# A change to a kernel

A Trainium2 kernel in Tile for eight cores. Each change is traced through the code before it is run; then its result is given, and at the end why.

## The inputs

From the reference program:

~~~python
kernel_name = 'mk_adaln_d1_jaxref_r8_e7967e'
~~~

The reference program's inputs, by name, type and shape, before any split over the cores:

~~~text
L0_attn_x: bfloat16 [4, 512, 256]
L0_attn_W_K: bfloat16 [16, 128, 256]
L0_attn_W_Q: bfloat16 [16, 128, 256]
L0_attn_W_V: bfloat16 [16, 128, 256]
L0_attn_W_O: bfloat16 [256, 2048]
L0_ffn_down_w: bfloat16 [256, 128]
L0_ffn_down_b: bfloat16 [128]
L0_ffn_up_w: bfloat16 [128, 256]
L0_ffn_up_b: bfloat16 [256]
L0_ffn_router_w: bfloat16 [256, 8]
L0_ffn_router_b: bfloat16 [8]
L0_ffn_shared_w1: bfloat16 [128, 128]
L0_ffn_shared_b1: bfloat16 [128]
L0_ffn_shared_w2: bfloat16 [128, 128]
L0_ffn_shared_b2: bfloat16 [128]
L0_ffn_core_w: bfloat16 [256, 256]
L0_ffn_core_b: bfloat16 [256]
L0_ffn_e0_w1: bfloat16 [128, 128]
L0_ffn_e0_b1: bfloat16 [128]
L0_ffn_e0_w2: bfloat16 [128, 128]
L0_ffn_e0_b2: bfloat16 [128]
L0_ffn_e1_w1: bfloat16 [128, 256]
L0_ffn_e1_b1: bfloat16 [256]
L0_ffn_e1_w2: bfloat16 [256, 128]
L0_ffn_e1_b2: bfloat16 [128]
L0_ffn_e2_w1: bfloat16 [128, 384]
L0_ffn_e2_b1: bfloat16 [384]
L0_ffn_e2_w2: bfloat16 [384, 128]
L0_ffn_e2_b2: bfloat16 [128]
L0_ffn_e3_w1: bfloat16 [128, 512]
L0_ffn_e3_b1: bfloat16 [512]
L0_ffn_e3_w2: bfloat16 [512, 128]
L0_ffn_e3_b2: bfloat16 [128]
L0_ffn_e4_w1: bfloat16 [128, 128]
L0_ffn_e4_b1: bfloat16 [128]
L0_ffn_e4_w2: bfloat16 [128, 128]
L0_ffn_e4_b2: bfloat16 [128]
L0_ffn_e5_w1: bfloat16 [128, 256]
L0_ffn_e5_b1: bfloat16 [256]
L0_ffn_e5_w2: bfloat16 [256, 128]
L0_ffn_e5_b2: bfloat16 [128]
L0_ffn_e6_w1: bfloat16 [128, 384]
L0_ffn_e6_b1: bfloat16 [384]
L0_ffn_e6_w2: bfloat16 [384, 128]
L0_ffn_e6_b2: bfloat16 [128]
L0_ffn_e7_w1: bfloat16 [128, 512]
L0_ffn_e7_b1: bfloat16 [512]
L0_ffn_e7_w2: bfloat16 [512, 128]
L0_ffn_e7_b2: bfloat16 [128]
L0_c: bfloat16 [4, 256]
L0_wmod: bfloat16 [256, 1536]
~~~

## The kernel

This version passes the check below. Parts that the changes do not touch are left out, as marked.

~~~python
import math
from contextlib import ExitStack
import concourse.bass as bass
from concourse import mybir
from concourse.kernels.custom_comms.operand import DstId, remote_transfer
from concourse.libnrt import (
    PhysicalAddress,
    get_dma_mask_from_physical,
    logical_to_physical_core_id,
)
BF = mybir.dt.bfloat16
F32 = mybir.dt.float32
F16 = mybir.dt.float16
ACTF = mybir.ActivationFunctionType
ALU = mybir.AluOpType
POOL = mybir.EngineType.Pool
GUARD_ENGINES = (mybir.EngineType.PE, mybir.EngineType.Activation, mybir.EngineType.DVE, mybir.EngineType.Pool)
# ... lines 18 to 20 left out
NH = 8
SCALE = 1.0 / math.sqrt(128.0)
LN_EPS = 1e-05
# ... lines 24 to 33 left out
def _phys(arm, rank):
    base = arm.logical - arm.logical % 8
    return logical_to_physical_core_id(base + rank, arm.node_id_4, trn_type="TRN2")
def _transfer(arm, dst_rank, src, dst, sem):
# ... lines 38 to 40 left out
    return bin(mask).count("1"), remote_transfer(
# ... lines 42 to 45 left out
        dst=dst,
    )
def kernel(tc, ins, outs):
    nc = tc.nc
    out = outs[0]
    I = {k[3:]: v for k, v in ins.items()}
    with ExitStack() as es:
        sb = es.enter_context(tc.tile_pool(name="sb", bufs=1))
        wk = es.enter_context(tc.tile_pool(name="wk", bufs=2))
        wk4 = es.enter_context(tc.tile_pool(name="wk4", bufs=4))
        wk3 = es.enter_context(tc.tile_pool(name="wk3", bufs=3))
        psc = es.enter_context(tc.tile_pool(name="psc", bufs=4, space=bass.MemoryType.PSUM))
        psz = es.enter_context(tc.tile_pool(name="psz", bufs=2, space=bass.MemoryType.PSUM))
        psg = es.enter_context(tc.tile_pool(name="psg", bufs=2, space=bass.MemoryType.PSUM))
        def sc_tile(dt=F32):
            return psc.tile([128, 512 if dt == F32 else 1024], dt, tag="sc", name="sc")
        def z_tile(dt=F32):
            return psz.tile([128, 512], dt, tag="z", name="z")
# ... lines 64 to 69 stand in the diff
        cT = sb.tile([128, 2], BF, name="cT")
        wmod = sb.tile([128, 2, 1536], BF, name="wmod")
        wm = I["wmod"].rearrange("(k p) j -> p k j", p=128)
        for k in range(2):
# ... lines 74 to 105 stand in the diff
                shared_outs=[recv[0][:], recv[1][:], gat[0][:], gat[1][:]],
# ... lines 107 to 138 stand in the diff
                for k in range(2):
                    nc.tensor.matmul(
                        mp[:, i : i + 1],
                        lhsT=wmod[:, k, first + i * 128 : first + (i + 1) * 128],
                        rhs=scb[:, k : k + 1],
                        start=(k == 0),
                        stop=(k == 1),
                    )
            nc.vector.tensor_copy(mcol[:, dst : dst + 2], mp[:, 0:2])
            nc.vector.tensor_scalar(mcol[:, dst + 2 : dst + 4], mp[:, 2:4], 1.0, None, ALU.add)
        wT = {w: sb.tile([128, 2, NH, 128], BF, name=f"wT{w}") for w in "QKV"}
        def vcopy(o, i):
            nc.vector.tensor_copy(o, i)
        def acopy(o, i):
            nc.scalar.copy(o, i)
        def transpose_w(w, h0, tp, copy):
            tv = tp.rearrange("p (c h q) -> p c h q", c=2, h=4)
            for c in range(2):
                for j in range(4):
                    nc.tensor.transpose(tv[:, c, j, :], wnat[w][:, h0 + j, c * 128 : (c + 1) * 128], ident[:])
# ... lines 159 to 166 stand in the diff
            halves = pair(kind)
            for i, w in enumerate("QK"):
                for c in range(2):
                    nc.tensor.matmul(
                        halves[i], lhsT=wT[w][:, c, h, :], rhs=hT[:, c, :], start=(c == 0), stop=(c == 1)
                    )
                (acopy, vcopy)[i](qkT[:, h, i, :], halves[i])
        def project_v(t, kind):
            halves = pair(kind)
            for hg in range(2):
                for c in range(2):
                    nc.tensor.matmul(
                        halves[hg],
                        lhsT=hT[:, c, t * 128 : (t + 1) * 128],
                        rhs=wT["V"][:, c, hg * 4 : hg * 4 + 4, :],
                        start=(c == 0),
                        stop=(c == 1),
                    )
                (acopy, vcopy)[hg](
                    V[:, t, hg * 4 : hg * 4 + 4, 0:128], halves[hg].rearrange("p (b q) -> p b q", q=128)
                )
        def clamp_bc(first, name):
            gp = g_tile()
            for k in range(2):
                nc.tensor.matmul(
# ... lines 192 to 204 stand in the diff
            tp = g_tile(BF)
            tv = tp[:].rearrange("p (h d) -> p h d", h=4)
            for j in range(4):
                for c in range(2):
                    f0 = (hg * 4 + j) * 128
                    nc.tensor.transpose(tv[:, j, c * 128 : (c + 1) * 128], wO[:, c, f0 : f0 + 128], ident[:])
            nc.vector.tensor_tensor(
# ... lines 212 to 219 stand in the diff
            for t in range(4):
                for c in range(2):
# ... lines 222 to 227 stand in the diff
                )
            transpose_w("Q", 4, sc_tile(BF)[:], acopy)
            transpose_w("K", 4, sc_tile(BF)[:], vcopy)
            project_qk(0, "z")
            project_qk(1, "sc")
            project_qk(2, "sc")
            transpose_w("V", 0, g_tile(BF)[:], acopy)
            project_qk(3, "z")
# ... lines 236 to 243 stand in the diff
            transpose_wo(0, ga)
            project_v(1, "z")
            mpz2 = g_tile()
            mod_cols(768, 4, mpz2)
            project_v(2, "sc")
            transpose_wo(1, ga)
            project_v(3, "sc")
        down_w = sb.tile([128, 2, 128], BF, name="down_w")
        nc.sync.dma_start(out=down_w[:], in_=I["ffn_down_w"].rearrange("(c p) l -> p c l", p=128))
        rw = sb.tile([128, 2, 8], BF, name="rw")
        nc.sync.dma_start(out=rw[:], in_=I["ffn_router_w"].rearrange("(c p) l -> p c l", p=128))
        rb = sb.tile([128, 8], BF, name="rb")
        nc.sync.dma_start(
            out=rb[:], in_=I["ffn_router_b"].rearrange("(o e) -> o e", o=1).broadcast_to([128, 8])
# ... lines 258 to 261 left out
        off = [0, 1, 3, 6, 10, 11, 13, 16]
        NCH = 20
        w1 = sb.tile([128, NCH + 1, 128], BF, name="w1")
        w2 = sb.tile([128, NCH + 1, 128], BF, name="w2")
        for e, h in enumerate(HID):
            n = h // 128
            o = off[e]
# ... lines 269 to 271 left out
            nc.sync.dma_start(
                out=w2[:, o : o + n, :], in_=I[f"ffn_e{e}_w2"].rearrange("(n q) l -> q n l", q=128)
            )
        for i, nm in enumerate(("shared_b1", "down_b", "shared_b2")):
            nc.sync.dma_start(
                out=brow[NCH + i : NCH + i + 1, :], in_=I[f"ffn_{nm}"].rearrange("(o p) -> o p", o=1)
            )
        for e, h in enumerate(HID):
            n = h // 128
            nc.sync.dma_start(out=b2[e : e + 1, :], in_=I[f"ffn_e{e}_b2"].rearrange("(o p) -> o p", o=1))
            nc.sync.dma_start(
                out=w1[:, off[e] : off[e] + n, :], in_=I[f"ffn_e{e}_w1"].rearrange("l (n q) -> l n q", q=128)
            )
        nc.sync.dma_start(out=w1[:, NCH, :], in_=I["ffn_shared_w1"][:, :])
        nc.sync.dma_start(out=w2[:, NCH, :], in_=I["ffn_shared_w2"][:, :])
# ... lines 287 to 293 left out
        ones = sb.tile([8, 128], BF, name="ones")
        nc.gpsimd.memset(ones[:], 1.0)
        onec = sb.tile([128, 1], F32, name="onec")
        nc.gpsimd.memset(onec[:], 1.0)
        sel = sb.tile([32, NCH + 1, 128], BF, name="sel")
        nc.gpsimd.memset(sel[:], 1.0)
        nc.gpsimd.affine_select(
            out=sel[:], in_=sel[:], pattern=[[-1, NCH + 1], [0, 128]], compare_op=ALU.is_equal,
            fill=0.0, base=0, channel_multiplier=1,
# ... lines 303 to 306 left out
        rbf = sb.tile([128, 8], F32, name="rbf")
        nc.gpsimd.tensor_tensor(rbf[:], rb[:], costv[:], ALU.add)
        R = [sb.tile([128, NH, 2], F32, name=f"R{p}") for p in range(2)]
        zT = [sb.tile([128, NH, 256], BF, name=f"zT{p}") for p in range(2)]
# ... lines 311 to 314 left out
        def scores(p, g):
            if p == 0:
                for h in (2 * g, 2 * g + 1):
                    s = sc_tile()
# ... lines 319 to 323 left out
                    nc.scalar.activation(pT[:].rearrange("p b q -> p (b q)"), s[:, 0:384], ACTF.Exp, scale=SCALE)
                    nc.gpsimd.affine_select(
                        out=pT[:, 0:3:2, :], in_=pT[:, 0:3:2, :], pattern=[[0, 2], [1, 128]],
                        compare_op=ALU.is_ge, fill=0.0, base=0, channel_multiplier=-1,
                    )
                    ptile[0, h] = pT
            else:
                q = qkT[:, g, 0, :]
                k = qkT[:, g, 1, :]
                s = sc_tile()
                s2 = sc_tile()
# ... lines 335 to 342 left out
                nc.scalar.activation(
                    pT[:, 0:3].rearrange("p b q -> p (b q)"), s[:, 0:384], ACTF.Exp, scale=SCALE
                )
                nc.gpsimd.affine_select(
                    out=pT[:, 0:3:2, :], in_=pT[:, 0:3:2, :], pattern=[[0, 2], [1, 128]],
                    compare_op=ALU.is_ge, fill=0.0, base=0, channel_multiplier=-1,
                )
                nc.scalar.activation(
                    pT[:, 3:7].rearrange("p b q -> p (b q)"), s2[:], ACTF.Exp, scale=SCALE
# ... lines 352 to 354 left out
        def attend(p, h):
            pT = ptile[p, h]
            z = z_tile()
            for t, blocks in enumerate(BLK[p]):
                for i, (j, b) in enumerate(blocks):
                    nc.tensor.matmul(
                        z[:, t * 129 : (t + 1) * 129], lhsT=pT[:, b, :], rhs=V[:, j, h, 0:129],
                        start=(i == 0), stop=(i == len(blocks) - 1),
                    )
            zv = z[:, 0:258].rearrange("p (t q) -> p t q", t=2)
            nc.vector.reciprocal(R[p][:, h, :], zv[:, :, 128])
            if h % 2 == 0:
                znt[p, h // 2] = wk3.tile([128, 2, 2, 128], BF, tag="zn", name="zn")
            nc.vector.tensor_tensor(
                znt[p, h // 2][:, h % 2], zv[:, :, 0:128],
                R[p][:, h, :].unsqueeze(2).broadcast_to([128, 2, 128]), ALU.mult,
            )
        def transpose_z(p, g, copy):
            tp = g_tile(BF)
            tv = tp[:, 0:512].rearrange("p (i t q) -> p i t q", i=2, t=2)
            for i in range(2):
                for t in range(2):
                    nc.tensor.transpose(tv[:, i, t, :], znt[p, g][:, i, t, :], ident[:])
# ... lines 378 to 392 stand in the diff
                    nk = 2 * p + t + 1
                    s = z_tile()
                    n = nk * 128
                    nc.tensor.matmul(
                        s[:, 0:n], lhsT=qkT[:, h, 0, (nk - 1) * 128 : n], rhs=qkT[:, h, 1, 0:n], start=True, stop=True
                    )
                    sf = wk.tile([128, 512], F32, tag="fs", name="fs")
                    vcopy(sf[:, 0:n], s[:, 0:n])
                    nc.gpsimd.affine_select(
                        out=sf[:, n - 128 : n], in_=sf[:, n - 128 : n], pattern=[[-1, 128]],
                        compare_op=ALU.is_ge, fill=-1e30, base=0, channel_multiplier=1,
                    )
                    m = wk.tile([128, 2], F32, tag="fm", name="fm")
                    nc.vector.reduce_max(m[:, 0:1], sf[:, 0:n], axis=mybir.AxisListType.X)
                    nc.vector.tensor_scalar(sf[:, 0:n], sf[:, 0:n], m[:, 0:1], None, ALU.subtract)
                    nc.scalar.activation(sf[:, 0:n], sf[:, 0:n], ACTF.Exp, scale=SCALE)
                    nc.vector.reduce_sum(m[:, 1:2], sf[:, 0:n], axis=mybir.AxisListType.X)
                    nc.vector.reciprocal(m[:, 1:2], m[:, 1:2])
                    pn = wk.tile([128, 512], BF, tag="fp", name="fp")
                    nc.vector.tensor_scalar(pn[:, 0:n], sf[:, 0:n], m[:, 1:2], None, ALU.mult)
                    tp = g_tile(BF)
                    for j in range(nk):
                        nc.tensor.transpose(tp[:, j * 128 : (j + 1) * 128], pn[:, j * 128 : (j + 1) * 128], ident[:])
                    pt = wk.tile([128, 512], BF, tag="ft", name="ft")
                    vcopy(pt[:, 0:n], tp[:, 0:n])
                    z = z_tile()
                    for j in range(nk):
                        nc.tensor.matmul(
                            z[:, 0:128], lhsT=V[:, j, h, 0:128], rhs=pt[:, j * 128 : (j + 1) * 128],
                            start=(j == 0), stop=(j == nk - 1),
# ... lines 423 to 428 stand in the diff
            a = wk.tile([128, 16], F32, tag="ka", name="ka")
            rv = R[p][:].rearrange("p h t -> p (h t)")
            nc.vector.tensor_scalar(a[:], rv, 2.0**-60, None, ALU.is_ge)
            nc.vector.scalar_tensor_tensor(a[:], rv, 2.0**60, a[:], ALU.is_le, ALU.mult)
            ksum[p] = wk.tile([128, 1], F32, tag="kb", name="kb")
            nc.vector.reduce_sum(ksum[p][:], a[:], axis=mybir.AxisListType.X)
        def check_2(p):
            ps = g_tile()
            nc.tensor.matmul(ps[0:1, 0:1], lhsT=ksum[p][:], rhs=onec[:], start=True, stop=True)
            okc[p] = sb.tile([1, 1], mybir.dt.int32, name=f"ok{p}")
            vcopy(okc[p][:], ps[0:1, 0:1])
        def guard(p):
            v = nc.values_load(okc[p][0:1, 0:1], engines=GUARD_ENGINES, min_val=0, max_val=2048)
# ... lines 442 to 444 left out
        def send(p):
            for arm in tc.SwitchCoreId([POOL], n=256):
                me = arm.logical % 8
                oth = 1 - me % 2
                n, tr = _transfer(arm, me ^ 1, at[p][:, oth, :], recv[p][:], cc.sems[p])
                assert n == 16
                cc.remote_dma_fused([tr])
            nc.vector.tensor_tensor(
                xa[p][:], at[p][:, bass.ds(half, 1), :].squeeze(1),
                x_sb[:, bass.ds(half + 2 * p, 1), :].squeeze(1), ALU.add,
            )
        h2T = [sb.tile([128, 2, 128], F16, name=f"h2T{p}") for p in range(2)]
        def tiny(name, n=8, dt=F32):
            return wk.tile([128, n], dt, tag=name, name=name)
        def receive(p):
            cc.wait_inc(cc.sems[p], 16, acquire=[recv[p][:]])
            xf = sb.tile([128, 256], F32, name=f"x1_{p}")
            nc.vector.tensor_tensor(xf[:], xa[p][:], recv[p][:], ALU.add)
            x1[p] = xf
            st = tiny("st", 6)
# ... lines 465 to 473 stand in the diff
            nc.vector.tensor_scalar(h2n[:], xf[:], mv2[:, 0:1], rs[:], ALU.subtract, ALU.mult)
            return h2n
        def norm_t(p, h2n):
            tp = g_tile(F16)
            for c in range(2):
                nc.tensor.transpose(tp[:, c * 128 : (c + 1) * 128], h2n[:, c * 128 : (c + 1) * 128], identh[:])
            for c in range(2):
                nc.vector.tensor_scalar(
                    h2T[p][:, c, :], tp[:, c * 128 : (c + 1) * 128], mcol[:, 6 + c : 7 + c], mcol[:, 4 + c : 5 + c],
                    ALU.mult, ALU.add,
                )
        def route_mm(p):
            dn = g_tile()
            for c in range(2):
                nc.tensor.matmul(dn[:, 0:128], lhsT=down_w[:, c, :], rhs=h2T[p][:, c, :], start=(c == 0), stop=(c == 1))
            for c in range(2):
                nc.tensor.matmul(dn[:, 128:136], lhsT=h2T[p][:, c, :], rhs=rw[:, c, :], start=(c == 0), stop=(c == 1))
            return dn
        def route_act(p, dn):
            gh = tiny("gh", 128, BF)
            nc.scalar.activation(gh[:], dn[:, 0:128], ACTF.Gelu, bias=bcol[:, NCH + 1 : NCH + 2])
            return gh
        def route_1(p, dn):
            lg = tiny("lg")
            nc.vector.tensor_tensor(lg[:], dn[:, 128:136], rbf[:], ALU.add)
            top = tiny("top")
# ... lines 500 to 507 stand in the diff
            mr = tiny("mr")
            nc.vector.match_replace(mr[:], t2[:], lg[:], 3e38)
            msk = tiny("msk")
# ... lines 511 to 518 stand in the diff
            ex = tiny("ex")
            nc.vector.scalar_tensor_tensor(ex[:], th[:], 1.0, den[:], ALU.add, ALU.mult)
            ssum = tiny("ssum", 1)
            nc.vector.reduce_sum(ssum[:], ex[:], axis=mybir.AxisListType.X)
# ... lines 523 to 540 stand in the diff
            )
            return hp_
        def hid_main(c0, hp_, gh):
            for j in range(min(4, NCH + 1 - c0)):
                nc.tensor.matmul(
                    hp_[:, j * 128 : (j + 1) * 128], lhsT=w1[:, c0 + j, :], rhs=gh[:],
                    start=False, stop=True, skip_group_check=True,
                )
        def hid_act(c0, hp_, hid):
            n = min(4, NCH + 1 - c0)
            nc.scalar.activation(
# ... lines 552 to 571 stand in the diff
                gy[:, 4 * i : 4 * i + 4, :], yp[i][:].rearrange("p (e l) -> p e l", e=4),
                gate[:, 4 * i : 4 * i + 4].unsqueeze(2).broadcast_to([128, 4, 128]), ALU.mult,
            )
        def y_shared(hid, gy):
            ys = g_tile()
            nc.tensor.matmul(ys[:, 0:128], lhsT=hid[:, NCH, :], rhs=w2[:, NCH, :], start=True, stop=True)
            nc.scalar.copy(gy[:, 8, :], ys[:, 0:128])
        def core_mm(gx):
            fo = g_tile()
            nc.tensor.matmul(fo[:, 0:256], lhsT=ones[0:1, :], rhs=obg[:], start=True, stop=False)
# ... lines 582 to 590 stand in the diff
            nc.tensor.matmul(fo[:, 0:256], lhsT=yT[:], rhs=upg[:], start=False, stop=True)
            res = sb.tile([128, 256], BF, name=f"res{p}")
            nc.vector.tensor_tensor(res[:], fo[:, 0:256], x1[p][:], ALU.add)
            return res
        def gather(p, res, queues):
            for arm in tc.SwitchCoreId([POOL], n=256):
                me = arm.logical % 8
                n, tr = _transfer(arm, 0, res[:], gat[p][:, me, :], cc.sems[2 + p])
                cc.remote_dma_fused([tr])
                if me == 0:
                    tot = sum(
                        bin(get_dma_mask_from_physical(_phys(arm, r), arm.pa.phys)).count("1") for r in range(8)
                    )
                    cc.wait_inc(cc.sems[2 + p], tot, acquire=[gat[p][:]])
            ov = out[:, :, :].rearrange("b (f h p) d -> p b f h d", f=2, h=2)
            for hh in range(2):
                queues[hh].dma_start(
                    out=ov[:, :, p, hh, :], in_=gat[p][:].rearrange("p (b h) d -> p b h d", h=2)[:, :, hh, :]
                )
        upg = sb.tile([128, 256], BF, name="upg")
        nc.gpsimd.tensor_tensor(upg[:], up_w[:], gb[:], ALU.mult)
        coreg = sb.tile([128, 2, 256], BF, name="coreg")
        for c in range(2):
            nc.gpsimd.tensor_tensor(coreg[:, c, :], core_w[:, c, :], gb[:], ALU.mult)
        ob = sb.tile([1, 256], F32, name="ob")
        nc.gpsimd.tensor_tensor(ob[:], obr[:, 0, :], obr[:, 1, :], ALU.add)
        obg = sb.tile([1, 256], BF, name="obg")
        nc.gpsimd.tensor_tensor(obg[:], ob[:], gb[0:1, :], ALU.mult)
        nc.gpsimd.tensor_scalar(w2[:, NCH, :], w2[:, NCH, :], 0.1, None, ALU.mult)
        bcol = sb.tile([128, 40], F32, name="bcol")
        gb1 = sb.tile([128, NCH], BF, name="gb1")
        dTn = sb.tile([128, 8], BF, name="dTn")
# ... lines 623 to 629 stand in the diff
            nc.tensor.transpose(bp[:, 32:40], b2[:], ident[0:8, 0:8])
            nc.vector.tensor_copy(bcol[:], bp[:, 0:40])
        def const_mm():
            dps = g_tile()
            for e, h in enumerate(HID):
                n = h // 128
                for j in range(n):
                    nc.tensor.matmul(
                        dps[:, e : e + 1], lhsT=w2[:, off[e] + j, :], rhs=gb1[:, off[e] + j : off[e] + j + 1],
                        start=(j == 0), stop=(j == n - 1),
                    )
            nc.vector.tensor_scalar(dTn[:], dps[:, 0:8], -1.0, None, ALU.mult)
            nc.vector.tensor_tensor(csum[:], bcol[:, 32:40], dps[:, 0:8], ALU.add)
# ... lines 643 to 654 stand in the diff
            for g in range(4):
                attend(0, 2 * g)
                attend(0, 2 * g + 1)
                if g < 2:
                    scores(0, g + 2)
# ... lines 660 to 673 stand in the diff
            transpose_z(1, 0, vcopy)
            guard(0)
            send(0)
            attend(1, 3)
            scores(1, 5)
            bias_cols()
            attend(1, 4)
            scores(1, 6)
            transpose_z(1, 1, vcopy)
            attend(1, 5)
# ... lines 684 to 759 stand in the diff
~~~

## The check

Each version is built for the chip and then run in the instruction-level simulator with its race detector on. The run must end, and the outputs must be finite and agree with the reference within bounds. A version can fail by a data race, a semaphore race, a deadlock, NaN or inf, wrong values, a read of memory that it has not written, or a refusal by the build. The simulator fills memory that was never written with NaN and refuses most reads of bytes that still belong to an earlier tile. Tile gives a tile its slot at its first write; tiles of one tag take their slots in the order in which the code first writes them, while other ready work may be reordered; a deadlock over slots is found when the kernel is built.

## Change 1, to the kernel above

~~~diff
--- before.py
+++ after.py
@@ -64,6 +64,7 @@
         def g_tile(dt=F32):
             return psg.tile([128, 512 if dt == F32 else 1024], dt, tag="g", name="g")
         x_sb = sb.tile([128, 4, 256], BF, name="x_sb")
+        E = mybir.EngineType
         xs = I["attn_x"][0].rearrange("(t p) d -> p t d", p=128)
         for t in (0, 2):
             nc.sync.dma_start(out=x_sb[:, t : t + 2], in_=xs[:, t : t + 2])
@@ -74,32 +75,63 @@
             nc.scalar.dma_start(
                 out=cT[:, k : k + 1], in_=I["c"][0:1, k * 128 : (k + 1) * 128].rearrange("o p -> p o")
             )
-        nc.scalar.dma_start(out=wmod[:, :, 0:512], in_=wm[:, :, 0:512])
         wnat = {w: sb.tile([128, NH, 256], BF, name=f"w{w}") for w in "QKV"}
         for h0 in (0, 4):
             for w in "QK":
                 src = I[f"attn_W_{w}"].rearrange("h p d -> p h d")
                 nc.sync.dma_start(out=wnat[w][:, h0 : h0 + 4], in_=src[:, h0 : h0 + 4])
+            if h0 == 0:
+                nc.sync.dma_start(out=wmod[:, :, 0:512], in_=wm[:, :, 0:512])
         nc.sync.dma_start(out=wnat["V"][:], in_=I["attn_W_V"].rearrange("h p d -> p h d"))
+        nc.sync.dma_start(out=wmod[:, :, 512:1536], in_=wm[:, :, 512:1536])
         wO = sb.tile([128, 2, 1024], BF, name="wO")
         nc.sync.dma_start(out=wO[:], in_=I["attn_W_O"].rearrange("(c p) f -> p c f", p=128))
-        nc.sync.dma_start(out=wmod[:, :, 512:1536], in_=wm[:, :, 512:1536])
-        ident = sb.tile([128, 128], BF, name="ident")
-        nc.gpsimd.memset(ident[:], 1.0)
-        nc.gpsimd.affine_select(
-            out=ident[:], in_=ident[:], pattern=[[-1, 128]], compare_op=ALU.is_equal,
-            fill=0.0, base=0, channel_multiplier=1,
-        )
-        mhalf = sb.tile([128, 4], F32, name="mhalf")
-        nc.vector.memset(mhalf[:], -0.5)
-        warm = sb.tile([128, 4], F32, name="warm")
-        nc.scalar.activation(warm[:], mhalf[:], ACTF.Exp)
-        identh = sb.tile([128, 128], F16, name="identh")
-        nc.gpsimd.tensor_copy(identh[:], ident[:])
         recv = [sb.tile([128, 256], BF, name=f"recv{p}") for p in range(2)]
         gat = [sb.tile([128, 8, 256], BF, name=f"gat{p}") for p in range(2)]
-        for p in range(2):
-            nc.vector.memset(gat[p][:], 0.0)
+        ident = sb.tile([128, 128], BF, name="ident")
+        identh = sb.tile([128, 128], F16, name="identh")
+        mhalf = sb.tile([128, 4], F32, name="mhalf")
+        warm = sb.tile([128, 4], F32, name="warm")
+        V = sb.tile([128, 4, NH, 132], BF, name="V")
+        mv = sb.tile([128, 4, 2], F32, name="mv")
+        rstd = sb.tile([128, 4], F32, name="rstd")
+        hn = sb.tile([128, 4, 256], F16, name="hn")
+        cf = sb.tile([128, 2], F32, name="cf")
+        sc_f = sb.tile([128, 2], F32, name="sc_f")
+        scb = sb.tile([128, 2], BF, name="scb")
+        scbc = sb.tile([128, 2, 128], BF, name="scbc")
+        def rstd_of(mv, n, dst):
+            nc.vector.tensor_scalar(dst, mv, LN_EPS, None, ALU.add)
+            nc.gpsimd.tensor_tensor(dst, dst, mhalf[:, 0:n], ALU.pow)
+        with tc.manual_schedule(engines={E.DVE, E.Pool, E.Activation}):
+            nc.vector.memset(mhalf[:], -0.5)
+            nc.gpsimd.memset(ident[:], 1.0)
+            nc.gpsimd.affine_select(
+                out=ident[:], in_=ident[:], pattern=[[-1, 128]], compare_op=ALU.is_equal,
+                fill=0.0, base=0, channel_multiplier=1,
+            )
+            nc.gpsimd.tensor_copy(identh[:], ident[:])
+            nc.gpsimd.memset(V[:, :, :, 128:129], 1.0)
+            nc.scalar.activation(warm[:], mhalf[:], ACTF.Exp)
+            for p in range(2):
+                nc.vector.memset(gat[p][:], 0.0)
+            for t in range(4):
+                st = wk.tile([128, 6], F32, tag="st", name="st")
+                nc.vector.bn_stats(st[:], x_sb[:, t, :])
+                nc.vector.bn_aggr(mv[:, t, :], st[:])
+                if t % 2:
+                    rstd_of(mv[:, t - 1 : t + 1, 1], 2, rstd[:, t - 1 : t + 1])
+            nc.scalar.activation(cf[:], cT[:], ACTF.Exp, scale=-1.0)
+            nc.vector.tensor_scalar(cf[:], cf[:], 1.0, None, ALU.add)
+            nc.vector.reciprocal(cf[:], cf[:])
+            for t in range(4):
+                nc.vector.tensor_scalar(
+                    hn[:, t, :], x_sb[:, t, :], mv[:, t, 0:1], rstd[:, t : t + 1], ALU.subtract, ALU.mult
+                )
+                if t == 1:
+                    nc.vector.tensor_tensor(sc_f[:], cf[:], cT[:], ALU.mult)
+                    nc.vector.tensor_copy(scb[:], sc_f[:])
+            nc.vector.tensor_copy(scbc[:], sc_f[:].unsqueeze(2).broadcast_to([128, 2, 128]))
         cc = es.enter_context(
             tc.collective(
                 replica_groups=[list(range(8))],
@@ -107,32 +139,6 @@
                 sems=4,
             )
         )
-        def rstd_of(mv, n, dst):
-            nc.vector.tensor_scalar(dst, mv, LN_EPS, None, ALU.add)
-            nc.gpsimd.tensor_tensor(dst, dst, mhalf[:, 0:n], ALU.pow)
-        mv = sb.tile([128, 4, 2], F32, name="mv")
-        rstd = sb.tile([128, 4], F32, name="rstd")
-        hn = sb.tile([128, 4, 256], F16, name="hn")
-        for t in range(4):
-            st = wk.tile([128, 6], F32, tag="st", name="st")
-            nc.vector.bn_stats(st[:], x_sb[:, t, :])
-            nc.vector.bn_aggr(mv[:, t, :], st[:])
-            if t % 2:
-                rstd_of(mv[:, t - 1 : t + 1, 1], 2, rstd[:, t - 1 : t + 1])
-        for t in range(4):
-            nc.vector.tensor_scalar(
-                hn[:, t, :], x_sb[:, t, :], mv[:, t, 0:1], rstd[:, t : t + 1], ALU.subtract, ALU.mult
-            )
-        cf = sb.tile([128, 2], F32, name="cf")
-        nc.scalar.activation(cf[:], cT[:], ACTF.Exp, scale=-1.0)
-        nc.vector.tensor_scalar(cf[:], cf[:], 1.0, None, ALU.add)
-        nc.vector.reciprocal(cf[:], cf[:])
-        sc_f = sb.tile([128, 2], F32, name="sc_f")
-        nc.vector.tensor_tensor(sc_f[:], cf[:], cT[:], ALU.mult)
-        scb = sb.tile([128, 2], BF, name="scb")
-        nc.vector.tensor_copy(scb[:], sc_f[:])
-        scbc = sb.tile([128, 2, 128], BF, name="scbc")
-        nc.vector.tensor_copy(scbc[:], sc_f[:].unsqueeze(2).broadcast_to([128, 2, 128]))
         mcol = sb.tile([128, 8], F32, name="mcol")
         def mod_cols(first, dst, mp):
             for i in range(4):
@@ -159,8 +165,6 @@
             copy(wT[w][:, :, h0 : h0 + 4, :], tv)
         hT = sb.tile([128, 2, 512], F16, name="hT")
         qkT = sb.tile([128, NH, 2, 512], BF, name="qkT")
-        V = sb.tile([128, 4, NH, 132], BF, name="V")
-        nc.gpsimd.memset(V[:, :, :, 128:129], 1.0)
         def pair(kind):
             return [sc_tile()[:], sc_tile()[:]] if kind == "sc" else [z_tile()[:], z_tile()[:]]
         def project_qk(h, kind):
@@ -192,13 +196,15 @@
                     gp[:, 0:256], lhsT=scbc[:, k, :], rhs=wmod[:, k, first : first + 256],
                     start=(k == 0), stop=(k == 1),
                 )
+            gs = wk.tile([128, 256], F32, tag="gs", name="gs")
             sgn = wk.tile([128, 256], F32, tag="sgn", name="sgn")
-            mag = wk.tile([128, 256], F32, tag="mag", name="mag")
             g = sb.tile([128, 256], F32, name=name)
-            nc.vector.tensor_scalar(sgn[:], gp[:, 0:256], 0.0, 2.0, ALU.is_ge, ALU.mult)
-            nc.vector.scalar_tensor_tensor(mag[:], sgn[:], -1.0, gp[:, 0:256], ALU.add, ALU.mult)
-            nc.vector.tensor_scalar(mag[:], mag[:], 0.25, None, ALU.max)
-            nc.vector.scalar_tensor_tensor(g[:], sgn[:], -1.0, mag[:], ALU.add, ALU.mult)
+            nc.scalar.copy(gs[:], gp[:, 0:256])
+            nc.gpsimd.tensor_scalar(sgn[:], gs[:], 0.0, 2.0, ALU.is_ge, ALU.mult)
+            nc.gpsimd.tensor_scalar(sgn[:], sgn[:], -1.0, None, ALU.add)
+            nc.gpsimd.tensor_tensor(gs[:], sgn[:], gs[:], ALU.mult)
+            nc.gpsimd.tensor_scalar(gs[:], gs[:], 0.25, None, ALU.max)
+            nc.gpsimd.tensor_tensor(g[:], sgn[:], gs[:], ALU.mult)
             return g
         wOT = sb.tile([128, NH, 256], BF, name="wOT")
         def transpose_wo(hg, ga):
@@ -212,8 +218,6 @@
                 wOT[:, hg * 4 : hg * 4 + 4, :], tv, ga[:].unsqueeze(1).broadcast_to([128, 4, 256]), ALU.mult
             )
         with tc.manual_schedule(engines={mybir.EngineType.PE}):
-            mpz = z_tile()
-            mod_cols(0, 0, mpz)
             transpose_w("Q", 0, sc_tile(BF)[:], acopy)
             transpose_w("K", 0, sc_tile(BF)[:], acopy)
             tph = [g_tile(F16), g_tile(F16)]
@@ -222,6 +226,7 @@
                     nc.tensor.transpose(
                         tph[c][:, t * 128 : (t + 1) * 128], hn[:, t, c * 128 : (c + 1) * 128], identh[:]
                     )
+            mod_cols(0, 0, z_tile())
             for c in range(2):
                 nc.vector.tensor_scalar(
                     hT[:, c, :], tph[c][:, 0:512], mcol[:, 2 + c : 3 + c], mcol[:, c : c + 1], ALU.mult, ALU.add
@@ -236,8 +241,8 @@
             project_qk(4, "sc")
             transpose_w("V", 4, g_tile(BF)[:], vcopy)
             project_qk(5, "sc")
+            ga = clamp_bc(512, "ga")
             project_qk(6, "z")
-            ga = clamp_bc(512, "ga")
             project_qk(7, "sc")
             gb = clamp_bc(1280, "gb")
             project_v(0, "sc")
@@ -378,15 +383,19 @@
             copy(zT[p][:, 2 * g : 2 * g + 2, :], tp[:, 0:512].rearrange("p (i q) -> p i q", i=2))
         x1 = [None, None]
         at = [sb.tile([128, 2, 256], BF, name=f"at{p}") for p in range(2)]
+        def w_o_tile(p, t):
+            ps = g_tile()
+            for h in range(NH):
+                nc.tensor.matmul(
+                    ps[:, 0:256], lhsT=zT[p][:, h, t * 128 : (t + 1) * 128], rhs=wOT[:, h, :],
+                    start=(h == 0), stop=(h == NH - 1),
+                )
+            return ps
+        def w_o_copy(p, t, ps):
+            vcopy(at[p][:, t, :], ps[:, 0:256])
         def w_o(p):
             for t in range(2):
-                ps = g_tile()
-                for h in range(NH):
-                    nc.tensor.matmul(
-                        ps[:, 0:256], lhsT=zT[p][:, h, t * 128 : (t + 1) * 128], rhs=wOT[:, h, :],
-                        start=(h == 0), stop=(h == NH - 1),
-                    )
-                vcopy(at[p][:, t, :], ps[:, 0:256])
+                w_o_copy(p, t, w_o_tile(p, t))
         def exact_attention(p):
             for h in range(NH):
                 for t in range(2):
@@ -423,6 +432,8 @@
                         )
                     vcopy(zT[p][:, h, t * 128 : (t + 1) * 128], z[:, 0:128])
             w_o(p)
+            if p == 1:
+                nc.scalar.activation(warm[:], warm[:], ACTF.Gelu)
         okc = [None, None]
         ksum = [None, None]
         def check_1(p):
@@ -465,9 +476,11 @@
             nc.vector.bn_stats(st[:], xf[:])
             mv2 = tiny("mv2", 2)
             nc.vector.bn_aggr(mv2[:], st[:])
+            return mv2
+        def receive_rs(mv2):
             rs = tiny("rs", 1)
             rstd_of(mv2[:, 1:2], 1, rs[:])
-            return mv2, rs
+            return rs
         def receive_b(p, mv2, rs):
             xf = x1[p]
             h2n = tiny("h2n", 256, F16)
@@ -500,8 +513,6 @@
             nc.vector.max(top[:], lg[:])
             dd = tiny("dd")
             nc.vector.tensor_scalar(dd[:], top[:], top[:, 0:1], None, ALU.subtract)
-            th = tiny("th")
-            nc.scalar.activation(th[:], dd[:], ACTF.Tanh, scale=0.5)
             t2 = tiny("t2")
             nc.vector.memset(t2[:], -3e38)
             nc.vector.tensor_copy(t2[:, 0:2], top[:, 0:2])
@@ -511,8 +522,12 @@
             nc.vector.tensor_scalar(msk[:], mr[:], 3e38, 0.5, ALU.is_equal, ALU.mult)
             sg = tiny("sg")
             nc.vector.tensor_scalar(sg[:], lg[:], top[:, 0:1], 2.0, ALU.is_ge, ALU.mult)
-            return th, msk, sg
-        def route_2(p, th, msk, sg):
+            return dd, msk, sg
+        def route_th(dd):
+            th = tiny("th")
+            nc.scalar.activation(th[:], dd[:], ACTF.Tanh, scale=0.5)
+            return th
+        def route_2(th):
             den = tiny("den")
             nc.vector.tensor_scalar(den[:], th[:], -1.0, 1.0, ALU.mult, ALU.add)
             nc.vector.reciprocal(den[:], den[:])
@@ -523,18 +538,20 @@
             nc.vector.reciprocal(ssum[:], ssum[:])
             dp = tiny("dp", 1)
             nc.vector.scalar_tensor_tensor(dp[:], ex[:, 1:2], -1.0, ssum[:], ALU.add, ALU.mult)
+            return dp
+        def route_tq(dp):
             tq = tiny("tq", 1)
             nc.scalar.activation(tq[:], dp[:], ACTF.Tanh, scale=-0.5)
             return tq
-        def route_3(p, tq, msk, sg):
+        def route_3(tq, msk, sg):
             gt = tiny("gt")
             nc.vector.tensor_scalar(gt[:], sg[:], -1.0, tq[:], ALU.add, ALU.mult)
-            gate = tiny("gate")
+            gate = tiny("gate", 8, F16)
             nc.vector.scalar_tensor_tensor(gate[:], gt[:], 1.0, msk[:], ALU.add, ALU.mult)
             return gate
         def hid_bias(c0):
             m = min(4, NCH + 1 - c0)
-            hp_ = sc_tile()
+            hp_ = z_tile() if c0 >= 16 else sc_tile()
             nc.tensor.matmul(
                 hp_[:, 0 : m * 128], lhsT=brow[:], rhs=sel[:, c0 : c0 + m, :],
                 start=True, stop=False, skip_group_check=True,
@@ -552,20 +569,14 @@
                 hid[:, c0 : c0 + n, :].rearrange("p a b -> p (a b)"), hp_[:, 0 : n * 128], ACTF.Gelu
             )
         def y_start():
-            yp = [z_tile(), z_tile()]
-            for i in range(2):
-                nc.tensor.matmul(
-                    yp[i][:], lhsT=ones[:], rhs=negD[:, 4 * i : 4 * i + 4, :], start=True, stop=False,
-                    skip_group_check=True,
-                )
-            return yp
+            return [z_tile(), z_tile()]
         def y_mm(i, yp, hid):
             for e in range(4 * i, 4 * i + 4):
                 n = HID[e] // 128
                 for j in range(n):
                     nc.tensor.matmul(
                         yp[i][:, (e % 4) * 128 : (e % 4 + 1) * 128], lhsT=hid[:, off[e] + j, :],
-                        rhs=w2[:, off[e] + j, :], start=False, stop=(j == n - 1), skip_group_check=True,
+                        rhs=w2[:, off[e] + j, :], start=(j == 0), stop=(j == n - 1),
                     )
         def y_gate(i, yp, gy, gate):
             nc.vector.tensor_tensor(
@@ -582,9 +593,18 @@
             for c in range(2):
                 nc.tensor.matmul(fo[:, 0:256], lhsT=gx[:, c, :], rhs=coreg[:, c, :], start=False, stop=False)
             return fo
-        def y_sum(tp, gy, es, first, last):
+        def gate_t(gate):
+            tp = g_tile(F16)
+            nc.tensor.transpose(tp[0:8, 0:128], gate[:], identh[:])
+            gT = wk.tile([8, 128], F16, tag="gT", name="gT")
+            nc.vector.tensor_copy(gT[:], tp[0:8, 0:128])
+            return gT
+        def y_sum(tp, gy, gT, es, first, last):
             for e in es:
-                nc.tensor.matmul(tp[:, 0:128], lhsT=gy[:, e, :], rhs=ident[:], start=(e == first), stop=(e == last))
+                if e == 9:
+                    nc.tensor.matmul(tp[:, 0:128], lhsT=negD[:], rhs=gT[:], start=(e == first), stop=(e == last))
+                else:
+                    nc.tensor.matmul(tp[:, 0:128], lhsT=gy[:, e, :], rhs=ident[:], start=(e == first), stop=(e == last))
         def y_up(p, tp, fo):
             yT = tiny("yT", 128, BF)
             nc.vector.tensor_scalar(yT[:], tp[:, 0:128], ct2[:], None, ALU.add)
@@ -623,7 +643,7 @@
         csum = sb.tile([128, 8], F32, name="csum")
         ct = sb.tile([128, 1], F32, name="ct")
         ct2 = sb.tile([128, 1], F32, name="ct2")
-        negD = sb.tile([8, 8, 128], BF, name="negD")
+        negD = sb.tile([8, 128], BF, name="negD")
         def bias_cols():
             bp = g_tile(BF)
             nc.tensor.transpose(bp[:, 0:32], brow[:], ident[0:32, 0:32])
@@ -643,12 +663,9 @@
         def const_finish():
             dp2 = g_tile(BF)
             nc.tensor.transpose(dp2[0:8, 0:128], dTn[:], ident[:])
-            nc.vector.tensor_tensor(
-                negD[:], sel[0:8, 0:8, :], dp2[0:8, 0:128].unsqueeze(1).broadcast_to([8, 8, 128]), ALU.mult
-            )
+            nc.vector.tensor_copy(negD[:], dp2[0:8, 0:128])
             nc.vector.reduce_sum(ct[:], csum[:], axis=mybir.AxisListType.X)
             nc.vector.scalar_tensor_tensor(ct2[:], bcol[:, NCH + 2 : NCH + 3], 0.1, ct[:], ALU.mult, ALU.add)
-        E = mybir.EngineType
         with tc.manual_schedule(engines={E.PE, E.Activation, E.DVE, E.Pool}):
             scores(0, 0)
             scores(0, 1)
@@ -660,14 +677,14 @@
                 else:
                     scores(1, g - 2)
                 if g:
-                    transpose_z(0, g - 1, acopy)
+                    transpose_z(0, g - 1, vcopy)
             attend(1, 0)
             check_1(0)
             scores(1, 2)
-            transpose_z(0, 3, acopy)
-            check_2(0)
+            transpose_z(0, 3, vcopy)
             attend(1, 1)
             scores(1, 3)
+            check_2(0)
             w_o(0)
             attend(1, 2)
             scores(1, 4)
@@ -684,76 +701,97 @@
             scores(1, 7)
             n0 = receive(0)
             attend(1, 6)
+            rs0 = receive_rs(n0)
             transpose_z(1, 2, vcopy)
-            h2n = receive_b(0, *n0)
             nc.scalar.activation(gb1[:], bcol[:, 0:NCH], ACTF.Gelu)
             attend(1, 7)
+            bs = [hid_bias(c0) for c0 in (0, 4, 8, 12)]
+            transpose_z(1, 3, vcopy)
             check_1(1)
+            h2n = receive_b(0, n0, rs0)
+            ps0 = w_o_tile(1, 0)
             norm_t(0, h2n)
-            bs = [hid_bias(c0) for c0 in (20, 0, 4, 8)]
-            transpose_z(1, 3, vcopy)
-            check_2(1)
+            w_o_copy(1, 0, ps0)
+            ps1 = w_o_tile(1, 1)
             dn = route_mm(0)
-            gh = route_act(0, dn)
-            r = route_1(0, dn)
             gx = wk.tile([128, 2, 128], BF, tag="gx", name="gx")
             nc.scalar.activation(gx[:], h2T[0][:], ACTF.Gelu)
-            w_o(1)
-            tq = route_2(0, *r)
+            gh = route_act(0, dn)
+            w_o_copy(1, 1, ps1)
+            check_2(1)
+            hid = wk.tile([128, NCH + 1, 128], BF, tag="hid", name="hid")
+            gy = wk.tile([128, 9, 128], BF, tag="gy", name="gy")
+            hid_main(0, bs[0], gh)
+            hid_main(4, bs[1], gh)
             guard(1)
             send(1)
-            hid = wk.tile([128, NCH + 1, 128], BF, tag="hid", name="hid")
-            gy = wk.tile([128, 9, 128], BF, tag="gy", name="gy")
-            for c0, b in zip((20, 0, 4, 8), bs):
-                hid_main(c0, b, gh)
-                hid_act(c0, b, hid)
-            const_mm()
-            gate = route_3(0, tq, *r[1:])
-            const_finish()
-            for c0 in (12, 16):
+            r = route_1(0, dn)
+            hid_act(0, bs[0], hid)
+            hid_act(4, bs[1], hid)
+            hid_main(8, bs[2], gh)
+            hid_act(8, bs[2], hid)
+            th = route_th(r[0])
+            dp = route_2(th)
+            hid_main(12, bs[3], gh)
+            hid_act(12, bs[3], hid)
+            for c0 in (16, 20):
                 b = hid_bias(c0)
                 hid_main(c0, b, gh)
                 hid_act(c0, b, hid)
+            tq = route_tq(dp)
+            const_mm()
+            gate = route_3(tq, *r[1:])
+            const_finish()
             yp = y_start()
             y_shared(hid, gy)
             y_mm(0, yp, hid)
+            y_mm(1, yp, hid)
+            n1 = receive(1)
+            rs1 = receive_rs(n1)
             y_gate(0, yp, gy, gate)
-            n1 = receive(1)
-            y_mm(1, yp, hid)
-            fo = core_mm(gx)
+            h2n = receive_b(1, n1, rs1)
+            gT = gate_t(gate)
             y_gate(1, yp, gy, gate)
-            h2n = receive_b(1, *n1)
-            ytp = g_tile()
-            y_sum(ytp, gy, (8, 0, 1, 2, 3, 4, 5, 6, 7), 8, 7)
-            res = y_up(0, ytp, fo)
-            bs = [hid_bias(c0) for c0 in (20, 0, 4, 8)]
+            bs = [hid_bias(c0) for c0 in (0, 4, 8, 12)]
             norm_t(1, h2n)
+            gx1 = wk.tile([128, 2, 128], BF, tag="gx", name="gx")
+            nc.scalar.activation(gx1[:], h2T[1][:], ACTF.Gelu)
             dn = route_mm(1)
             gh = route_act(1, dn)
+            bs = [hid_bias(c0) for c0 in (16, 20)] + bs
             r = route_1(1, dn)
-            gather(0, res, (nc.sync, nc.sync))
             hid1 = wk.tile([128, NCH + 1, 128], BF, tag="hid", name="hid")
             gy1 = wk.tile([128, 9, 128], BF, tag="gy", name="gy")
-            for c0, b in zip((20, 0, 4, 8), bs):
-                hid_main(c0, b, gh)
-                hid_act(c0, b, hid1)
-            tq = route_2(1, *r)
+            hid_main(16, bs[0], gh)
+            hid_act(16, bs[0], hid1)
+            hid_main(20, bs[1], gh)
+            hid_act(20, bs[1], hid1)
+            hid_main(0, bs[2], gh)
+            hid_act(0, bs[2], hid1)
+            th = route_th(r[0])
+            hid_main(4, bs[3], gh)
+            hid_act(4, bs[3], hid1)
+            dp = route_2(th)
+            hid_main(8, bs[4], gh)
+            hid_act(8, bs[4], hid1)
+            tq = route_tq(dp)
+            hid_main(12, bs[5], gh)
+            hid_act(12, bs[5], hid1)
+            gate = route_3(tq, *r[1:])
+            fo = core_mm(gx)
+            ytp = g_tile()
+            y_sum(ytp, gy, gT, (8, 9, 0, 1, 2, 3, 4, 5, 6, 7), 8, 7)
+            res = y_up(0, ytp, fo)
+            gather(0, res, (nc.sync, nc.sync))
             yp = y_start()
-            for c0 in (12, 16):
-                b = hid_bias(c0)
-                hid_main(c0, b, gh)
-                hid_act(c0, b, hid1)
-            gate = route_3(1, tq, *r[1:])
             y_shared(hid1, gy1)
+            gT = gate_t(gate)
             y_mm(0, yp, hid1)
             y_gate(0, yp, gy1, gate)
-            gx = wk.tile([128, 2, 128], BF, tag="gx", name="gx")
-            nc.scalar.activation(gx[:], h2T[1][:], ACTF.Gelu)
             y_mm(1, yp, hid1)
-            fo = core_mm(gx)
+            y_gate(1, yp, gy1, gate)
+            fo = core_mm(gx1)
             ytp = g_tile()
-            y_sum(ytp, gy1, (8, 0, 1, 2, 3), 8, 7)
-            y_gate(1, yp, gy1, gate)
-            y_sum(ytp, gy1, (4, 5, 6, 7), 8, 7)
+            y_sum(ytp, gy1, gT, (8, 9, 0, 1, 2, 3, 4, 5, 6, 7), 8, 7)
             res = y_up(1, ytp, fo)
             gather(1, res, (nc.sync, nc.scalar))
~~~

### Trace

1. The hunks in order.
- H1–H2: `E` moves up. The `wmod` loads move to the sync queue. Constants, `V` ones, layer norm and the silu of `cT` go into a `manual_schedule` on DVE, Pool and Activation, before `tc.collective`.
- H3–H4: the old copies of those blocks leave.
- H5: `clamp_bc` copies PSUM to `gs`, then works on Pool. Tag `mag` goes, `gs` comes.
- H6–H7: `mod_cols(0, 0, z_tile())` follows the `hn` transposes; `ga` moves ahead of `project_qk(6)`.
- H8–H9: `w_o` is split; a Gelu on `warm` enters `exact_attention(1)`.
- H10–H12: `receive` and the routing are split; `gate` becomes F16; `hid_bias` takes tag `z` for c0 >= 16.
- H13–H14: `negD` leaves the `yp` banks and becomes entry 9 of `y_sum`, with a new `gT`.
- H15–H16: `negD` is [8, 128].
- H17–H18: the main schedule is reordered.

2. Is each name in the early block written before it is read?
- `mhalf` gets -0.5 first on DVE; `warm` and both `rstd_of` calls follow.
- `ident` is filled before `identh` copies it.
- t=0 and t=1 write `mv[:, 0:2]`, then `rstd[:, 0:2]`; t=2 and t=3 write the other half. `hn` starts after all four.
- `sc_f` is written at t == 1, and `scbc` reads it after the loop.
- `cf` goes ACT exp, DVE add, DVE reciprocal, then the product with `cT`, which is x·sigmoid(x) as before.

3. Can the fixed order of that block form a cycle? DVE waits on Pool only for `rstd` (at `hn`) and on ACT only for `cf`. Pool waits on DVE only for the sums with `LN_EPS` and `mhalf`. ACT waits for `mhalf` and the `cT` load. Every wait points backwards in the written order. The four `st` tiles use two slots, each freed by its `bn_aggr`.

4. Do the `wmod` loads cover the reads? Columns 0:512 and 512:1536 are loaded. The reads are 0:512, 512:768, 768:1280 and 1280:1536. Both loads are still there.

5. `clamp_bc`: does Pool touch PSUM? `nc.scalar.copy(gs[:], gp[:, 0:256])` is the only PSUM read; the Pool operands are `gs`, `sgn` and `g`, all SBUF F32. For value -0.1: sgn 0, then -1; gs 0.1, then 0.25; g = -0.25. For 0.4: sgn 2, then 1; g = 0.4. The old formula gives the same. The Trainium skill's GPSIMD page warns that consecutive Pool instructions are no barrier between cores; here each lane reads its own partition, and Tile supplies the dependencies.

6. PSUM in the projection part. PE order is now Q and K transposes (two `sc`), `tph` (both `g`), then `mod_cols` in one `z`. The `hT` operations need `tph` and `mcol`; `mcol` needs that `z`, `scb` and the `wmod` columns 0:512. `project_qk(0, "z")` needs two `z`, the first freed by the `mcol` copies. `ga` takes a `g` slot after `transpose_w("V", 4, ...)`, and its ACT copy frees it.

7. `g` slots around `guard(1)`, where there are only two. `ps0` takes a, `norm_t` takes b. The `h2T` operations free b for `ps1`; `w_o_copy(1, 0, ps0)` frees a for `dn`. `w_o_copy(1, 1, ps1)` frees b for `check_2(1)`, whose `vcopy` frees it again. But `route_1`, the last reader of `dn`, now follows `guard(1)`. Does `exact_attention` starve with `dn` held? Lines 442–444 of `guard` are left out; taking it to call `exact_attention`, each trip has one `g` alive: `tp`, freed by `vcopy(pt...)`. `w_o` also makes one tile, copies it and then makes the next. One slot suffices, since slots come from a free pool rather than a strict rotation. Both `z` slots are free there too, because `hid_bias(16)` comes later. The `sc` tiles holding open bias groups are not touched inside.

8. `sc` slots: four biases (0, 4, 8, 12) follow `attend(1, 7)`; the `s` and `s2` of `scores(1, 7)` are drained by exps earlier on ACT. The second pass takes four again after `hid_act` of 0 to 12. No fifth is asked for in between.

9. `z` slots: pass 0 takes `hid_bias(16)` and `(20)`, freed by `hid_act`, then `yp[0]` and `yp[1]`, freed by `y_gate(0)` and `y_gate(1)`. Pass 1's biases for 16 and 20 come after both gates on DVE and after `route_mm(1)` on PE. The second `yp` comes after both `hid_act` calls. Is the list aligned? `bs` becomes 16, 20, 0, 4, 8, 12, and the calls use indices 0 to 5 with exactly those c0.

10. `y_mm` with `start=(j == 0)`: four experts share a bank, so each start clears the bank's bits. The Trainium skill's PSUM page says bits are cleared, not data, and the groups run one after another: expert 0 has finished before expert 1 starts, in disjoint columns. No partial sum is lost. Dropping the seed is covered, as every column is overwritten by its own j == 0.

11. The moved correction. Before: gate[n,e]·(y[n,e,l] − D[e,l]), summed. Now entry 9 adds `lhsT=negD` [8, l] times `rhs=gT` [8, n], giving out[l, n] = Σ negD[e,l]·gate[n,e], the same orientation as `gy` against `ident`. `dTn` carries the minus. First is 8 and last is 7, and 9 lies between, so the flags are right. BF against F16 is a pair `wT` and `hT` already form. The transpose of `gate` is F16 in, F16 out, with 128 columns from offset 0, which meets the pairwise write rule.

12. Is F16 for `gate` too coarse? Values lie between 0 and 1; eleven bits exceed the BF of `gy`. `route_3(tq, *r[1:])` receives `msk` and `sg`, since `r` is (dd, msk, sg).

13. Longer lives in `wk` (two slots). `gx` and `gx1`, `hid` and `hid1`, `gy` and `gy1` are two each, with pass 0's `gx` and `gy` read after pass 1's appear. No third is made. `gate` and `gT` are two each as well.

14. Late `g` order: `const_mm`, `const_finish`, `y_shared`, `gate_t`, `norm_t(1)` and `dn` are each drained by an earlier-written DVE or ACT operation. `fo` and `ytp` then hold both; `y_up(0)` drains them before the second `y_shared`. PE's `gate_t` waits for `route_3`, which waits for `tq`, which waits for `dp`; none of these waits on later PE work.

15. Across cores: Pool order is `send(1)`, the wait of `receive(1)`, then `gather(0)` and `gather(1)`. A partner's `send(1)` needs only its own attention and the earlier `receive(0)`. `gather(0)` on rank 0 waits for sends that depend on exchanges already complete. Semaphores and counts are unchanged. The DVE `xf` of `receive(1)` stands before `y_gate(0)`, which only delays it.

16. Weighing: no fault was followed to a failure. The riskiest new access is `dn` living across `guard(1)` with two `g` banks, closed by `vcopy(okc[p][:], ps[0:1, 0:1])` freeing the other bank and by the one-at-a-time use in `exact_attention`. A slot deadlock there is the remaining doubt; the new y correction comes next. The forecast is a pass.

Verdict before the run: it passes the check (chance of passing: 79 in 100).

### Result

The version deadlocked.

~~~text
concourse.bass_interp.DeadlockException: Deadlock detected!
Tile g_1642 (needed by I-1626, BassTileConditionalBlock from kernel.py::453) is waiting for a slot of tag 'g' (without tag= or offset=, a tile's tag is its name) of pool 'psg' (bufs=2); only 1 of that tag's slots is held (by g_1589), but this control-flow block can't start until as many are free as its body uses.
If the tiles on a line above must be live at the same time, raise bufs= for their tag or give some of them another tag.
Core 0, ins I-2080, BassTileSwitchBlock from kernel.py::457 deadlocked waiting for instruction I-2068, InstTensorCopy from kernel.py::157 to complete in instruction I-2080
Core 0, ins I-2080, BassTileSwitchBlock from kernel.py::457 deadlocked waiting for instruction I-2078, InstTensorCopy from kernel.py::157 to complete in instruction I-2080
Core 0, ins I-2080, BassTileSwitchBlock from kernel.py::457 deadlocked waiting for instruction I-1626, BassTileConditionalBlock from kernel.py::453 to start in instruction I-2080
Core 0, ins I-2337, InstTensorTensor from kernel.py::463 deadlocked waiting for instruction I-2068, InstTensorCopy from kernel.py::157 to complete in instruction I-2337
Core 0, ins I-2337, InstTensorTensor from kernel.py::463 deadlocked waiting for instruction I-2078, InstTensorCopy from kernel.py::157 to complete in instruction I-2337
Core 0, ins I-2337, InstTensorTensor from kernel.py::463 deadlocked waiting for instruction I-1626, BassTileConditionalBlock from kernel.py::453 to start in instruction I-2337
Core 0, ins I-2339, InstTensorTensor from kernel.py::511 deadlocked waiting for instruction I-2337, InstTensorTensor from kernel.py::463 to start in instruction I-2339
Core 0, ins I-2341, InstMax from kernel.py::513 deadlocked waiting for instruction I-2339, InstTensorTensor from kernel.py::511 to complete in instruction I-2341
[cut]
~~~

## Trying a fix

The message says block I-1626, likely guard(1)'s exact attention, needs every `g` slot its body uses before it starts: both, while g_1589 holds one. Step 7 counted one live tile inside and missed this entry rule. g_1589 is `dn`: `ps1` and the `check_2(1)` tile are copied out before `guard(1)`, but the `lg` add of `route_1` (I-2339, line 511, followed by InstMax I-2341) reads `dn` after it. DVE's fixed order puts I-2339 behind I-2337, the `xa` add of `send(1)`, which waits for I-1626. That closes a cycle. Moving `route_1` below `send(1)` set it off. The repair can drain `dn` before the guard; moving the call up does so and leaves the pools alone. At `guard(0)` every earlier `g` tile already has its copy written first.

~~~diff
--- before.py
+++ after.py
@@ -724,7 +724,7 @@
             hid_main(0, bs[0], gh)
             hid_main(4, bs[1], gh)
+            r = route_1(0, dn)
             guard(1)
             send(1)
-            r = route_1(0, dn)
             hid_act(0, bs[0], hid)
             hid_act(4, bs[1], hid)
~~~

`route_1` needs only `dn` and `rbf`, so DVE can finish it before the guard, and both `g` slots are then free; both `z` slots are free too, since `hid_bias(16)` comes later. `dd`, `msk` and `sg` live across the block in tags that its printed body does not use. The remaining risk is a second fault hidden by the deadlock, in the late order of `g` and `z` tiles or in the new correction; recounting those found none. Chance of passing: 85 in 100.

The patched version passed the check.

The run confirms that draining `dn` ahead of `guard(1)` is enough for this check; the patched version was not run on a chip. The patch cures the fault. It gives up the later place of the whole of `route_1(0, dn)`, although only its `lg` add reads `dn`, so the rest of `route_1` now precedes the `xa` add of `send(1)` on DVE. No guard follows `route_mm(1)`, so pass 1 needs no mend.

## Why change 1 failed

The message states the rule: the block "can't start until as many are free as its body uses". Tag `g` has `bufs=2`, so a tile held across a block that uses both slots must not depend, for its release, on work behind that block. Before the change, `route_1(0, dn)` stood ahead of `guard(1)`, and the later `w_o(1)` tiles were copied out before the guard too.

On a chip. The build stops while the instructions are being ordered, so no program exists and nothing reaches a chip.

The trace in hindsight. Step 7 went wrong. It saw that "`route_1`, the last reader of `dn`, now follows `guard(1)`", then concluded "One slot suffices, since slots come from a free pool rather than a strict rotation." It had the fixed order in view and could have asked what must be free at the block's start. The whole-block slot rule itself is stated by the message, and no printed line of the kernel shows it. The lines of `guard` that open the block are left out, so that its body is `exact_attention(1)` is inferred from the names, the message and the patched run.

Step 16 did name this spot as the riskiest but closed it with `vcopy(okc[p][:], ps[0:1, 0:1])`, which frees only the other slot, and with the one-at-a-time use inside the block, which is step 7's error again. The slot walks of steps 8, 9 and 14 are not contradicted by the result; the patched version keeps those orders.

Some slips had no part in the failure. Step 15 put "the wait of `receive(1)`" into Pool's order, but `cc.wait_inc` as called here only announces the count and holds no engine; what waits is the DVE `xf` add that reads `recv[1]`, and for a gather the DMAs that read `gat[p]`. Step 1 miscounted the hunks: the diff has 20, not 18, and its labels are off from the `ga` move, which is hunk 8, onward. It also has both `wmod` loads move to the sync queue, but only the load of columns 0:512 changes queue; the load of columns 512:1536 was on `nc.sync` before.

To carry over. When a reorder moves a tile's last reader past a conditional block whose body uses the same pool tag, check that the block's slots are free before it starts, not merely that its peak use would fit beside the held tile. An in-order engine placing that reader behind the block closes the cycle.
